# A change to a kernel

A Trainium2 kernel in raw Bass. Each change is traced through the code before it is run; then its result is given, and at the end why.

## The inputs

From the reference program:

~~~python
kernel_name = 'mk_gnn_resnorm_d1_gnn_r32_7b1ed2'
~~~

The reference program's inputs, by name, type and shape:

~~~text
x: float32 [50000, 160]
src: int32 [50000]
dst: int32 [50000]
edge_attr_16: float32 [50000, 16]
edge_attr_4: float32 [50000, 4]
node_vec1: float32 [50000, 1]
L0_gnn_Wfc1: float32 [16, 64]
L0_gnn_Wfc2: float32 [64, 192]
L0_gnn_Wsc0: float32 [64, 64]
L0_gnn_Wsc1: float32 [32, 32]
L0_gnn_Wl1_0: float32 [64, 64]
L0_gnn_Wl1_1: float32 [32, 32]
L0_gnn_Wl2_s: float32 [96, 64]
L0_gnn_Wl2_v: float32 [96, 32]
L0_gnn_Wa: float32 [96, 1]
~~~

## The kernel

This version passes the check below. Parts that the changes do not touch are left out, as marked.

~~~python
from contextlib import ExitStack
import concourse.bass as bass
from concourse import mybir
P = 128
F32 = mybir.dt.float32
I32 = mybir.dt.int32
ALU = mybir.AluOpType
ACT = mybir.ActivationFunctionType
AX_X = mybir.AxisListType.X
MUL0, MUL1 = 64, 32
VEC = 3 * MUL1
D = MUL0 + VEC
FC_IN, FC_H = 16, 64
HID = MUL0 + MUL1
BLOCK = 8
PAIRS = BLOCK // 2
QUAD = 4
GAT_RING = 3
FIRST = 3
GROUP = 4
RING = 4
X_RING = 6
REST = 6
EPS = 1e-5
XW = 1 + D
G_TURNED = MUL1
G_SPREAD = MUL1 + XW
G_Q = 0, G_SPREAD + MUL0 + 1
G_X1 = G_Q[0] + MUL1, G_Q[1] + MUL1
G_A = G_X1[0] + VEC, G_SPREAD + MUL0
G_X0 = G_A[0] + 1
GW = 2 * (G_X1[1] - G_X1[0])
GATE, CNT, LABEL = 0, 1 + D, 2 + D
SW = 2 + D
AW = 3 + D
RCNT, GRA = SW, SW + 1
HALF = 64
WP = 60
WC_ROWS = 3
WINDOW = WC_ROWS * WP
Y_A = MUL1
Y_C = Y_A + 1 + D
YW = Y_C + 1 + MUL0
W_H = 0
W_W = W_H + PAIRS * P
W_E0 = W_W + 2 * P
W_E1 = W_E0 + P
W_YA = W_E1 + P
W_Y1 = W_YA + MUL1 + 1 + MUL0
W_SA = W_Y1 + VEC + 1 + MUL0
W_SB = W_SA + P
WC = W_SB + P
LAST = D - P
def gnn_kernel(nc, turned, spread, x_g, src_t, dst_t, dst_rows, sh_t, ea_t, weights, out):
    NP = turned.shape[0]
    T = src_t.shape[1]
    NB = T // BLOCK
    NQ = T // 2
    NS = T // QUAD
    NG = NP // (P * GROUP)
    NT = NP // P
    EP = T * P
    BASE = EP + WINDOW
    ROWS = NP + P
    EARLY = -(-RING * GROUP * WINDOW // (BLOCK * P))
    FILL = max(f for f in range(1, 9) if ROWS // P % f == 0)
    CH = 4
    assert NB > 2 * FIRST and NG // RING > 2 and NG % 2 == 0 and T <= 512 and NT < CH * P
    inv8, inv32 = MUL0 ** -0.5, MUL1 ** -0.5
    inv96 = HID ** -0.5
    inv_fc = FC_H ** -0.5
    rows = nc.dram_tensor("rows", [BASE + ROWS, AW], F32, kind="Internal").ap()
    starts_dram = nc.dram_tensor("starts_dram", [CH * P], F32, kind="Internal").ap()
    with ExitStack() as ctx:
        def sb(name, shape, dt=F32):
            return ctx.enter_context(nc.sbuf_tensor(name, shape, dt))
        def sem(name):
            return ctx.enter_context(nc.semaphore(name))
        ps = ctx.enter_context(nc.psum_tensor("ps", [P, 8, 512], F32))
        wt = sb("wt", [P, WC])
# ... lines 81 to 90 left out
        eas = sb("eas", [P, NB, P])
# ... lines 92 to 114 left out
        g_same = sb("g_same", [P, P])
        g_junk = sb("g_junk", [P, P])
        g_later = sb("g_later", [P, 1])
        g_spare = sb("g_spare", [P, 1])
        g_moved = sb("g_moved", [P, 1])
        g_row = sb("g_row", [P, 1], I32)
        g_sum = sb("g_sum", [P, AW])
        g_label = sb("g_label", [P, ROWS // P])
        gat = sb("gat", [P, GAT_RING * 2, GW])
        sha = sb("sha", [P, 4, QUAD, 4])
        qprod = sb("qprod", [P, QUAD, 3, MUL1])
        t_sb = sb("t_sb", [P, 2, 3, 2, P])
        h_sb = sb("h_sb", [P, 2, 2, P])
        e_sb = sb("e_sb", [P, 2, 4 * P])
        mid = sb("mid", [P, 2, 2, 2, 2, P])
        z = sb("z", [P, 2, 2, 1 + D])
        msg = sb("msg", [P, BLOCK, AW])
        xin = sb("xin", [P, X_RING, GROUP, XW])
        win = sb("win", [P, RING, 2, WC_ROWS, AW])
# ... lines 134 to 149 left out
        def scratch(tile, first, dims, dt=F32):
            flat = tile[:].rearrange("p g k w -> p (g k w)")[:, first:first + dims[0] * dims[1]]
            return flat.bitcast(dt).rearrange("p (a b) -> p a b", b=dims[1])
        below = scratch(fin, 0, (CH, T))
        seq = scratch(res, 0, (2, T), I32)
        greater = scratch(res, 2 * T, (1, T)).squeeze(1)
        picked = scratch(res, 3 * T, (CH, P), I32)
        picked_below = scratch(res, 3 * T + CH * P, (CH, P))
        t_ps = ps[:, 0:2, 0:3 * P].rearrange("p k (c e) -> p k c e", e=P)
        h_ps = ps[:, 0:2, 3 * P:4 * P]
        e_ps = ps[:, 2:4, :]
        w_ps = ps[:, 4:6, :]
        y_ps = ps[:, 6:8, 0:YW]
        heads_ps = ps[:, 6:8, YW:YW + T // 2]
        wrong_ps = ps[0:1, 6, YW + T // 2:YW + T // 2 + 1]
        g_ps = ps[:, 7, 0:SW]
        xt_ps = ps[:, 0:2, :].rearrange("p c (k e) -> p (c k) e", e=P)
        agg_ps = [ps[:, n:n + 2, :].rearrange("p c (k e) -> p (c k) e", k=2) for n in (2, 6)]
        sca_ps = ps[:, 4, :].rearrange("p (k w) -> p k w", k=GROUP)
        scb_ps = ps[:, 5, 0:P].rearrange("p (k w) -> p k w", k=GROUP)
        srcs_in = sem("srcs_in")
        tables_in = sem("tables_in")
        rest_in = sem("rest_in")
        weights_in = sem("weights_in")
        order_in = sem("order_in")
# ... lines 175 to 214 left out
        t_out = sem("t_out")
        h_out = sem("h_out")
        e_ready = sem("e_ready")
        e_out = [sem(f"e_out{t}") for t in range(2)]
# ... lines 219 to 224 left out
        msg_ready = [sem(f"msg_ready{t}") for t in range(2)]
# ... lines 226 to 262 left out
        block = ctx.enter_context(nc.Block())
        def edge_steps(step, between={}):
            for d in range(NS + 3):
                step(d)
                if d in between:
                    between[d]()
        def alive(d, behind):
            return 0 <= d - behind < NS
        def node_steps(engine, step):
            for g in range(NG + 8):
                step(g // RING, g % RING)
        def group_alive(i, b, behind):
            return not isinstance(i, int) or 0 <= RING * i + b - behind < NG
        def group_has(i, b, behind):
            return not isinstance(i, int) or RING * i + b - behind >= 0
        def groups(i, b, behind=0):
            return RING * i + (b - behind + 1)
        def side(h):
            return slice(h * HALF, h * HALF + WP)
        def block_rows(ap, first):
            return ap[bass.ds(first * P, P), :]
        @block.sync
        def _(sp):
# ... lines 286 to 289 left out
            sp.dma_start(srcs[:], src_t).then_inc(srcs_in, 16)
            sp.dma_start(wt[:], weights).then_inc(weights_in, 16)
            sp.dma_start(ea_all[:, first[1]], ea_t[:, first[1]]).then_inc(weights_in, 16)
            sp.dma_start(sh_all[:, first[0]], sh_t[:, first[0]]).then_inc(tables_in, 16)
# ... lines 294 to 298 left out
            for n in range(2):
                sp.dma_start(seq[:, n, :], dst_rows[n:n + EP].rearrange("(p k) -> p k", p=P)
                             ).then_inc(order_in, 16)
            sp.wait_ge(gathered[BLOCK - 1], 16)
            sp.dma_start(sh_all[:, rest], sh_t[:, rest]).then_inc(rest_in, 16)
            for n in range(REST):
                part = slice((2 + (NB - 2) * n // REST) * P, (2 + (NB - 2) * (n + 1) // REST) * P)
                sp.dma_start(ea_all[:, part], ea_t[:, part]).then_inc(rest_in, 16)
            sp.wait_ge(pads_ready, 1)
            sp.dma_start(rows[EP:BASE, :].rearrange("(p c) w -> p (c w)", c=WC_ROWS),
                         pads[:].rearrange("p c w -> p (c w)")).then_inc(pads_out, 16)
            def store_messages(i):
                for half in range(2):
                    sp.wait_ge(msg_ready[1], PAIRS * i + (2 * half + 2))
                    sp.dma_start(
                        rows[bass.ds(i * (BLOCK * P) + half * (4 * P), 4 * P), :].rearrange(
                            "(p n) w -> p (n w)", n=4),
                        msg[:, 4 * half:4 * half + 4, :].rearrange("p n w -> p (n w)")
                    ).then_inc(messages_out[half], 16)
            store_messages(0)
            sp.wait_ge(starts_ready, 1)
            with nc.allow_non_contiguous_dma("one number of each tile of nodes, once"):
                sp.dma_start(starts_dram.rearrange("(c p o) -> p c o", p=P, o=1),
                             starts[:].unsqueeze(2)).then_inc(starts_out, 16)
            sp.wait_ge(starts_out, 16)
            sp.dma_start(start_row[:], starts_dram.rearrange("(o n) -> o n", o=1)
                         ).then_inc(starts_in, 16)
            def load_nodes(g):
                n = g % X_RING
                sp.dma_start(xin[:, n].rearrange("p k w -> p (k w)"), block_rows(x_g, g)
                             ).then_inc(x_in[n], 16)
# ... lines 330 to 348 left out
            with sp.If(is_general != 0):
                store_messages(NB - 1)
                for half in range(2):
                    sp.wait_ge(messages_out[half], 16 * NB)
                sp.wait_ge(pads_out, 16)
                sp.wait_ge(zeros_set, 2)
# ... lines 355 to 363 left out
                def load_tile(t):
                    sp.dma_start(g_msg[:], rows[bass.ds(t * P, P), :]).then_inc(g_loaded, 16)
                    sp.dma_start(g_dst[:], dst_rows[bass.ds(t * P, P)].partition_broadcast(P)
                                 ).then_inc(g_loaded, 16)
# ... lines 368 to 374 left out
            with sp.Else():
                for half in range(2):
                    sp.wait_ge(messages_out[half], 16 * EARLY)
                for b in range(RING):
                    load_windows(0, b)
                store_messages(NB - 1)
                for half in range(2):
                    sp.wait_ge(messages_out[half], 16 * NB)
                sp.wait_ge(pads_out, 16)
            def step(i, b):
                if group_alive(i, b, 0):
                    if group_has(i, b, RING):
                        load_windows(i, b)
                    if group_has(i, b, RING) and group_alive(i, b, RING - X_RING):
                        sp.wait_ge(pre_ready, groups(i, b, RING))
                        sp.wait_ge(ra_ready, groups(i, b, RING))
                        load_nodes(RING * (i - 1) + b + X_RING)
                if b % 2 == 1 and group_alive(i, b, 8):
                    sp.wait_ge(fin_ready, groups(i, b, 8))
                    sp.dma_start(block_rows(out, i * (RING // 2) + (b - 9) // 2),
                                 fin[:, b - 1:b + 1].rearrange("p g k w -> p (g k w)")
                                 ).then_inc(stored[b // 2], 16)
# ... lines 397 to 400 left out
        def _(pool):
            nc.gpsimd.memset(ident[:], 0.0).then_inc(consts_set, 1)
            nc.gpsimd.memset(msg[:, :, CNT], 1.0).then_inc(consts_ready, 1)
            nc.gpsimd.memset(ones[:], 1.0).then_inc(consts_ready, 1)
            nc.gpsimd.memset(eps[:], EPS).then_inc(consts_ready, 1)
# ... lines 406 to 410 left out
            def more_constants():
# ... lines 412 to 430 left out
                nc.gpsimd.affine_select(out=later_mask[:], in_=later_mask[:],
                                        compare_op=ALU.is_gt, fill=0.0, base=0,
                                        pattern=[[1, P]], channel_multiplier=-1
                                        ).then_inc(mask_ready, 1)
            def step(d):
                if not alive(d, 0):
                    return
                for k in range(2):
                    slot = d % GAT_RING * 2 + k
                    if d >= GAT_RING:
                        pool.wait_ge(t_ready, 2 * (d - GAT_RING) + k + 1)
                    pool.sem_inc(gather_go, 1)
                    for t, of, first in ((0, turned, G_TURNED), (1, spread, G_SPREAD)):
                        tile = QUAD * d + 2 * k + t
                        pool.indirect_dma_start(
                            out=gat[:, slot, first:first + of.shape[1]], out_offset=None, in_=of,
                            in_offset=bass.IndirectOffsetOnAxis(ap=srcs[:, tile:tile + 1], axis=0)
                        ).then_inc(gathered[2 * slot + t], 16)
            def find_windows():
                pool.wait_ge(at_tile_i_ready, 1)
                for c in range(CH):
                    pool.indirect_dma_start(
                        out=picked[:, c, :], out_offset=None,
                        in_=dst_rows.rearrange("(t p) -> t p", p=P),
                        in_offset=bass.IndirectOffsetOnAxis(ap=at_tile_i[:, c:c + 1], axis=0)
                    ).then_inc(picked_in, 16)
            edge_steps(step, {0: more_constants, 3: find_windows})
            pool.wait_ge(prepared, 1)
            with pool.If(pool.value_load(general_i[0:1, 0:1], min_val=0, max_val=1) != 0):
                with pool.Fori(0, T) as t:
# ... lines 461 to 463 left out
                    pool.indirect_dma_start(
                        out=rows, out_offset=bass.IndirectOffsetOnAxis(ap=g_row[:, 0:1], axis=0),
                        in_=g_sum[:], in_offset=None, compute_op=ALU.add).then_inc(g_added, 16)
            def step(i, b):
                b0, b3 = b % 2, (b - 3) % 2
                if group_alive(i, b, 0):
                    n = (RING * i + b) % X_RING
                    pool.wait_ge(x_in[n], 16 * ((RING * i + b) // X_RING + 1))
                    if group_has(i, b, 2):
                        pool.wait_ge(xt_ready, groups(i, b, 2))
                    nc.gpsimd.tensor_tensor(
                        xa[:, b0, GROUP, :].rearrange("p (k w) -> p k w", k=GROUP),
                        xin[:, n, :, 1 + P:XW],
                        xin[:, n, :, 0:1].broadcast_to([P, GROUP, LAST]), ALU.mult)
                    nc.gpsimd.tensor_tensor(
                        xa[:, b0, 0:GROUP, :], xin[:, n, :, 1:1 + P],
                        xin[:, n, :, 0:1].broadcast_to([P, GROUP, P]), ALU.mult
                    ).then_inc(xa_ready, 1)
                    pool.wait_ge(win_in[b], 16 * GROUP * (i + 1))
                    if group_has(i, b, 2):
                        pool.wait_ge(hot_ready, groups(i, b, 2))
                    nc.gpsimd.tensor_tensor(
                        lab[:, b0], win[:, b, :, :, LABEL],
                        tile_base[:, bass.ds((RING * i + b) * 2, 2)].unsqueeze(2)
                        .broadcast_to([P, 2, WC_ROWS]), ALU.subtract).then_inc(lab_ready, 1)
                if group_alive(i, b, 3):
                    slot = (b - 3) % RING
                    pool.wait_ge(agg_ready, groups(i, b, 3))
                    pool.wait_ge(pre_ready, groups(i, b, 3))
                    if group_has(i, b, 3 + RING):
                        pool.wait_ge(fin_ready, groups(i, b, 3 + RING))
                    nc.gpsimd.tensor_tensor(res[:, slot], agg[:, b3], pre[:, b3], ALU.add
                                            ).then_inc(res_ready, 1)
            node_steps(pool, step)
        @block.tensor
        def _(pe):
            pe.wait_ge(weights_in, 32)
            pe.wait_ge(consts_ready, 4)
            pe.wait_ge(wy_ready, 8)
            def turn(q, k):
                p = 2 * q + k
                row = q % 2 * 2 + k
                if p >= 2:
                    pe.wait_ge(h_out, p - 1)
                    pe.wait_ge(t_out, p - 1)
                nc.tensor.matmul(h_ps[:, k], wt[:, W_H + row * P:W_H + (row + 1) * P],
                                 eas[:, q // 2, :], start=True, stop=True)
                pe.wait_ge(q_ready, q + 1)
                slot = q % GAT_RING * 2 + k
                nc.tensor.transpose(t_ps[:, k, 0, :], gat[:, slot, G_X0:G_X0 + P], ident[:])
                for t in range(2):
                    last = nc.tensor.transpose(t_ps[:, k, 1 + t, :],
                                               gat[:, slot, G_Q[t]:G_Q[t] + P], ident[:])
                last.then_inc(t_ready, 1)
            def weigh(q):
                b = q % 2
                pe.wait_ge(t_out, 2 * q + 2)
                if q >= 1:
                    for t in range(2):
                        pe.wait_ge(e_out[t], q)
                for t in range(2):
                    nc.tensor.matmul(e_ps[:, t, 2 * P:4 * P], wt[:, W_E1:W_E1 + P],
                                     t_sb[:, b, 1 + t].rearrange("p k e -> p (k e)"),
                                     start=True, stop=True)
                for t in range(2):
                    half = slice(t * MUL0, (t + 1) * MUL0)
                    last = nc.tensor.matmul(e_ps[:, t, 0:2 * P], wt[half, W_E0:W_E0 + P],
                                            t_sb[half, b, 0].rearrange("p k e -> p (k e)"),
                                            start=True, stop=True)
                last.then_inc(e_ready, 1)
                pe.wait_ge(h_out, 2 * q + 2)
                if q >= 1:
                    for t in range(2):
                        pe.wait_ge(mid_ready[t], q)
                for c in range(2):
                    w = W_W + c * P
                    for t in range(2):
                        half = slice(t * FC_H, (t + 1) * FC_H)
                        last = nc.tensor.matmul(w_ps[:, t, 2 * c * P:2 * (c + 1) * P],
                                                wt[half, w:w + P],
                                                h_sb[half, b].rearrange("p k e -> p (k e)"),
                                                start=True, stop=True)
                last.then_inc(w_ready, 1)
            def combine(q, k):
                p = 2 * q + k
                if p == 0:
                    pe.wait_ge(heads_out, 2)
                for t in range(2):
                    pe.wait_ge(mid_ready[t], q + 1)
                    if p >= 1:
                        pe.wait_ge(msg_ready[t], p)
                    nc.tensor.matmul(y_ps[:, t, 0:W_Y1 - W_YA], mid[:, q % 2, t, 0, k, :],
                                     wy[:, 0:W_Y1 - W_YA], start=True, stop=True)
                    nc.tensor.matmul(y_ps[:, t, W_Y1 - W_YA:YW], mid[:, q % 2, t, 1, k, :],
                                     wy[:, W_Y1 - W_YA:W_SA - W_YA],
                                     start=True, stop=True).then_inc(y_ready[t], 1)
            def step(d):
                if alive(d, 3):
                    combine(d - 3, 0)
                if alive(d, 0):
                    for k in range(2):
                        turn(d, k)
                if alive(d, 3):
                    combine(d - 3, 1)
                if alive(d, 1):
                    weigh(d - 1)
            def spread_heads():
                pe.wait_ge(heads_ready, 1)
                for n in range(2):
                    last = nc.tensor.matmul(heads_ps[:, n, :], ones[0:1, :],
                                            heads[:, n * (T // 2):(n + 1) * (T // 2)],
                                            start=True, stop=True)
                last.then_inc(heads_spread, 1)
                pe.wait_ge(wrong_ready, 1)
                nc.tensor.matmul(wrong_ps, wrong[:], ones[:, 0:1], start=True,
                                 stop=True).then_inc(wrong_summed, 1)
            def wait_rest():
                pe.wait_ge(rest_in, 16 + 16 * REST)
            edge_steps(step, {1: spread_heads, 3: wait_rest})
            pe.wait_ge(prepared, 1)
            with pe.If(pe.value_load(general_i[0:1, 0:1], min_val=0, max_val=1) != 0):
                with pe.Fori(0, T) as t:
                    pe.wait_ge(g_same_ready, t + 1)
                    nc.tensor.matmul(g_ps, g_same[:], g_msg[:, 0:SW], start=True,
                                     stop=True).then_inc(g_summed, 1)
            def step(i, b):
                if group_alive(i, b, 0):
                    if group_has(i, b, 1):
                        pe.wait_ge(xt_out, groups(i, b, 1))
                    pe.wait_ge(xa_ready, groups(i, b))
                    for k in range(GROUP + 1):
                        last = nc.tensor.transpose(xt_ps[:, k, :], xa[:, b % 2, k, :], ident[:])
                    last.then_inc(xt_ready, 1)
                if group_alive(i, b, 1):
                    b1 = (b - 1) % 2
                    pe.wait_ge(hot_ready, groups(i, b, 1))
                    if group_has(i, b, 3):
                        pe.wait_ge(agg_ready, groups(i, b, 3))
                    for k in range(2):
                        for c in range(WC_ROWS):
                            for h in range(2):
                                last = nc.tensor.matmul(
                                    agg_ps[b1][:, 2 * h + k, 0:SW], hot[side(h), b1, k, c, :],
                                    win[side(h), (b - 1) % RING, k, c, 0:SW],
                                    start=c == 0, stop=c == WC_ROWS - 1)
                    last.then_inc(agg_done, 1)
                    pe.wait_ge(xt_out, groups(i, b, 1))
                    if group_has(i, b, 2):
                        pe.wait_ge(pre_ready, groups(i, b, 2))
                    for k in range(GROUP):
                        nc.tensor.matmul(sca_ps[:, k, :], xt[:, b1, k, :],
                                         wy[:, W_SA - W_YA:W_SB - W_YA], start=True, stop=True)
                    last = nc.tensor.matmul(scb_ps.rearrange("p k w -> p (k w)"),
                                            xt[:, b1, GROUP, :],
                                            wy[:, W_SB - W_YA:WC - W_YA], start=True, stop=True)
                    last.then_inc(sc_ready, 1)
            for t in range(2):
                pe.wait_ge(msg_ready[t], NQ)
            node_steps(pe, step)
        @block.scalar
        def _(act):
            act.wait_ge(consts_ready, 4)
            nc.scalar.activation(std[:, 0, 0:1], eps[:], ACT.Silu).then_inc(table_ready, 1)
            def take_turned(q, k):
                p, b = 2 * q + k, q % 2
                act.wait_ge(t_ready, p + 1)
                if q >= 2:
                    act.wait_ge(w_ready, q - 1)
                    act.wait_ge(e_ready, q - 1)
                nc.scalar.activation(h_sb[:, b, k, :], h_ps[:, k], ACT.Silu,
                                     scale=FC_IN ** -0.5).then_inc(h_out, 1)
                nc.scalar.activation(t_sb[:, b, :, k, :], t_ps[:, k], ACT.Copy).then_inc(t_out, 1)
            def take_second(q, k):
                p = 2 * q + k
                for t in range(2):
                    act.wait_ge(y_ready[t], p + 1)
                    if p >= 2:
                        act.wait_ge(msg_ready[t], p - 1)
                    nc.scalar.activation(z[:, k, t, 0:1 + MUL0], y_ps[:, t, Y_C:YW],
                                         ACT.Copy).then_inc(zc_ready[t], 1)
            def step(d):
                if alive(d, 3):
                    take_second(d - 3, 0)
                if alive(d, 0):
                    for k in range(2):
                        take_turned(d, k)
                if alive(d, 3):
                    take_second(d - 3, 1)
                if alive(d, 1):
                    q = d - 1
                    act.wait_ge(e_ready, q + 1)
                    for t in range(2):
                        if q >= 1:
                            act.wait_ge(mid_ready[t], q)
                        nc.scalar.activation(e_sb[:, t, :], e_ps[:, t], ACT.Copy
                                             ).then_inc(e_out[t], 1)
            edge_steps(step)
            def step(i, b):
                b0, b1 = b % 2, (b - 1) % 2
                if group_alive(i, b, 5):
                    past = (b - 5) % RING
                    act.wait_ge(stats_ready, groups(i, b, 5))
                    if group_has(i, b, 5 + RING):
                        act.wait_ge(rstd_ready, groups(i, b, 5 + RING))
                    else:
                        act.wait_ge(table_ready, 1)
                    nc.scalar.activation(std[:, past], stats[:, past, :, 2], ACT.Sqrt,
                                         scale=1.0 / D, bias=eps[:, 0:1]).then_inc(std_ready, 1)
                if group_alive(i, b, 0):
                    act.wait_ge(xt_ready, groups(i, b))
                    if group_has(i, b, 2):
                        act.wait_ge(sc_ready, groups(i, b, 2))
                    nc.scalar.activation(xt[:, b0, 0:GROUP].rearrange("p k e -> p (k e)"),
                                         ps[:, 0, :], ACT.Copy)
                    nc.scalar.activation(xt[:, b0, GROUP], xt_ps[:, GROUP, :], ACT.Copy
                                         ).then_inc(xt_out, 1)
                if group_alive(i, b, 2):
                    act.wait_ge(coef_ready, groups(i, b, 2))
                    if group_has(i, b, 4):
                        act.wait_ge(res_ready, groups(i, b, 4))
                    for k in range(GROUP):
                        last = nc.scalar.activation(agg[:, b0, k, :], agg_ps[b0][:, k, 1:1 + D],
                                                    ACT.Copy, scale=coef[:, b0, k:k + 1])
                    last.then_inc(agg_ready, 1)
                if group_alive(i, b, 5):
                    act.wait_ge(shift_ready, groups(i, b, 5))
                    if past % 2 == 0 and group_has(i, b, 5 + RING):
                        act.wait_ge(stored[past // 2], 16 * (i + (b - 5 - past) // RING))
                    for k in range(GROUP):
                        last = nc.scalar.activation(fin[:, past, k, :], res[:, past, k, :],
                                                    ACT.Identity, bias=shift[:, past, k:k + 1],
                                                    scale=rstd[:, past, k:k + 1])
                    last.then_inc(fin_ready, 1)
            node_steps(act, step)
        @block.vector
        def _(dve):
            dve.wait_ge(weights_in, 32)
            nc.vector.tensor_scalar(wy[:, 0:W_Y1 - W_YA], wt[:, W_YA:W_Y1], inv_fc * inv8 * inv96,
                                    None, ALU.mult).then_inc(wy_ready, 1)
            nc.vector.tensor_scalar(wy[0:MUL1, W_Y1 - W_YA:W_SA - W_YA], wt[0:MUL1, W_Y1:W_SA],
                                    inv_fc * inv32 * inv96 * 3 ** -0.5, None,
                                    ALU.mult).then_inc(wy_ready, 1)
            for m in range(3):
                part = slice((m + 1) * MUL1, (m + 2) * MUL1)
                nc.vector.tensor_scalar(wy[part, W_Y1 - W_YA:W_SA - W_YA], wt[part, W_Y1:W_SA],
                                        inv_fc * inv32 * inv96, None,
                                        ALU.mult).then_inc(wy_ready, 1)
            nc.vector.tensor_scalar(wy[0:MUL0, W_SA - W_YA:W_SB - W_YA], wt[0:MUL0, W_SA:W_SB],
                                    inv8, None, ALU.mult).then_inc(wy_ready, 1)
            nc.vector.tensor_scalar(wy[MUL0:P, W_SA - W_YA:W_SB - W_YA], wt[MUL0:P, W_SA:W_SB],
                                    inv32, None, ALU.mult).then_inc(wy_ready, 1)
            nc.vector.tensor_scalar(wy[:, W_SB - W_YA:WC - W_YA], wt[:, W_SB:WC], inv32,
                                    None, ALU.mult).then_inc(wy_ready, 1)
            dve.wait_ge(tables_in, 32)
            nc.vector.tensor_copy(dsts[:], dsts_i[:]).then_inc(dsts_ready, 1)
            dve.wait_ge(consts_ready, 4)
            dve.wait_ge(dsts_ready, 1)
            def slots(q):
                return slice(q % GAT_RING * 2, q % GAT_RING * 2 + 2)
            def prepare(q):
                ring = q % 4
                for n in range(QUAD):
                    dve.wait_ge(gathered[q % GAT_RING * QUAD + n], 16 * (q // GAT_RING + 1))
                if q >= 4:
                    dve.wait_ge(msg_ready[1], 2 * (q - 4) + 2)
                step = G_A[1] - G_A[0]
                a = gat[:, slots(q), G_A[0]:G_A[0] + 2 * step].rearrange(
                    "p k (t w) -> p k t w", t=2)[:, :, :, 0:1]
                nc.vector.tensor_tensor(
                    sha[:, ring].rearrange("p (k t) m -> p k t m", t=2),
                    shs[:, QUAD * q:QUAD * (q + 1), :].rearrange("p (k t) m -> p k t m", t=2),
                    a.broadcast_to([P, 2, 2, 4]), ALU.mult).then_inc(sha_ready, 1)
                tiles = gat[:, slots(q), :].rearrange("p k (t w) -> p (k t) w", t=2)
                if q >= 1:
                    dve.wait_ge(q_ready, q)
                dve.wait_ge(sha_ready, q + 1)
                nc.vector.tensor_tensor(
                    qprod[:],
                    tiles[:, :, G_X1[0]:G_X1[0] + VEC].rearrange("p t (m u) -> p t m u", m=3),
                    sha[:, ring, :, 1:4].unsqueeze(3).broadcast_to([P, QUAD, 3, MUL1]),
                    ALU.mult).then_inc(qprod_ready, 1)
                dve.wait_ge(qprod_ready, q + 1)
                nc.vector.tensor_reduce(tiles[:, :, G_Q[0]:G_Q[0] + MUL1],
                                        qprod[:].rearrange("p t m u -> p t u m"), AX_X,
                                        ALU.add).then_inc(q_ready, 1)
            def multiply(q, t):
                dve.wait_ge(w_ready, q + 1)
                dve.wait_ge(e_out[t], q + 1)
                if q >= 2:
                    dve.wait_ge(y_ready[t], 2 * (q - 2) + 2)
                nc.vector.tensor_tensor(
                    mid[:, q % 2, t].rearrange("p c k e -> p (c k e)"), w_ps[:, t], e_sb[:, t],
                    ALU.mult).then_inc(mid_ready[t], 1)
            def label(q):
                half = slice(q % 2 * QUAD, (q % 2 + 1) * QUAD)
                if q >= 2:
                    dve.wait_ge(messages_out[q % 2], 16 * (q // 2))
                nc.vector.tensor_copy(msg[:, half, LABEL], dsts[:, QUAD * q:QUAD * (q + 1)]
                                      ).then_inc(label_ready, 1)
            def finish(q, k):
                p, ring = 2 * q + k, q % 4
                for t in range(2):
                    n = 2 * k + t
                    dve.wait_ge(zc_ready[t], p + 1)
                    if p >= 2:
                        dve.wait_ge(msg_ready[t], p - 1)
                    nc.vector.tensor_tensor(
                        z[:, k, t, 1 + MUL0:].rearrange("p (m v) -> p m v", m=3),
                        y_ps[:, t, 0:MUL1].unsqueeze(1).broadcast_to([P, 3, MUL1]),
                        sha[:, ring, n, 1:4].unsqueeze(2).broadcast_to([P, 3, MUL1]),
                        ALU.mult).then_inc(zb_ready[t], 1)
                    dve.wait_ge(zb_ready[t], p + 1)
                    nc.vector.scalar_tensor_tensor(
                        out=msg[:, q % 2 * QUAD + n, 0:1 + D], in0=y_ps[:, t, Y_A:Y_C],
                        scalar=sha[:, ring, n, 0:1], in1=z[:, k, t, :],
                        op0=ALU.mult, op1=ALU.add).then_inc(msg_ready[t], 1)
            def step(d):
                if alive(d, 2):
                    multiply(d - 2, 0)
                if alive(d, 3):
                    label(d - 3)
                    finish(d - 3, 0)
                if alive(d, 2):
                    multiply(d - 2, 1)
                if alive(d, 3):
                    finish(d - 3, 1)
                if alive(d, -1):
                    prepare(d + 1)
            def prepare_order():
                dve.wait_ge(order_in, 48)
                nc.vector.tensor_copy(heads[:], heads_i[:]).then_inc(heads_ready, 1)
                nc.vector.tensor_tensor(greater, seq[:, 0, :], seq[:, 1, :],
                                        ALU.is_gt).then_inc(greater_ready, 1)
                dve.wait_ge(iotas_set, 7)
                for ap in (column, tile_base, bound, node_base, g_label, g_spare):
                    nc.vector.tensor_copy(ap[:], ap[:].bitcast(I32)).then_inc(iotas_ready, 1)
                dve.wait_ge(greater_ready, 1)
                nc.vector.tensor_reduce(wrong[:], greater, AX_X, ALU.add
                                        ).then_inc(wrong_ready, 1)
            def prepare_tiles():
                dve.wait_ge(heads_spread, 1)
                dve.wait_ge(wrong_summed, 1)
# ... lines 806 to 821 left out
                nc.vector.tensor_copy(at_tile_i[:], at_tile[:]).then_inc(at_tile_i_ready, 1)
            def clear():
                nc.vector.memset(zeros[:], 0.0).then_inc(zeros_set, 1)
                nc.vector.memset(g_sum[:], 0.0).then_inc(zeros_set, 1)
            def prepare_starts():
                dve.wait_ge(picked_in, 16 * CH)
                nc.vector.tensor_tensor(picked_below, picked,
                                        bound[:].unsqueeze(2).broadcast_to([P, CH, P]),
                                        ALU.is_lt).then_inc(picked_below_ready, 1)
                dve.wait_ge(picked_below_ready, 1)
                nc.vector.tensor_reduce(in_tile[:], picked_below, AX_X, ALU.add
                                        ).then_inc(in_tile_ready, 1)
                dve.wait_ge(in_tile_ready, 1)
                nc.vector.scalar_tensor_tensor(out=starts[:], in0=at_tile[:], scalar=float(P),
                                               in1=in_tile[:], op0=ALU.mult, op1=ALU.add
                                               ).then_inc(starts_ready, 1)
# ... lines 838 to 853 left out
                nc.vector.tensor_tensor(moved_start[:], node_base[:], start_row[:, 0:NT],
                                        ALU.subtract).then_inc(moved_start_ready, 1)
                dve.wait_ge(general_ready, 1)
                nc.vector.tensor_copy(general_i[:], general[:])
                dve.wait_ge(moved_start_ready, 1)
                nc.vector.scalar_tensor_tensor(out=start_i[:], in0=moved_start[:],
                                               scalar=general[:, 0:1],
                                               in1=start_row[:, 0:NT], op0=ALU.mult, op1=ALU.add
                                               ).then_inc(prepared, 1)
            def wait_rest():
                dve.wait_ge(rest_in, 16 + 16 * REST)
            prepare(0)
            edge_steps(step, {0: prepare_order, 1: prepare_tiles, 2: wait_rest, 3: clear,
                              4: prepare_starts, 6: prepare_flag})
            dve.wait_ge(prepared, 1)
            with dve.If(dve.value_load(general_i[0:1, 0:1], min_val=0, max_val=1) != 0):
                dve.wait_ge(mask_ready, 1)
                dve.wait_ge(zeros_set, 2)
                with dve.Fori(0, T) as t:
                    dve.wait_ge(g_loaded, 32 * t + 32)
                    nc.vector.tensor_scalar(g_same[:], g_dst[:], g_msg[:, LABEL:AW], None,
                                            ALU.is_equal).then_inc(g_same_ready, 1)
# ... lines 876 to 893 left out
            def take_stats(b, c):
                return nc.vector.bn_stats(
                    stats[:, b, 2 * c:2 * c + 2, :].rearrange("p k n -> p (k n)"),
                    res[:, b, 2 * c:2 * c + 2, :].rearrange("p k w -> p w k"))
            def step(i, b):
                b0, past = b % 2, (b - 5) % RING
                if group_alive(i, b, 2):
                    nodes = (RING * i + b - 2) % X_RING
                    g = groups(i, b, 2)
                    dve.wait_ge(agg_done, g)
                    nc.vector.tensor_scalar(cnt[:, b0], agg_ps[b0][:, :, CNT], 1.0, None,
                                            ALU.max).then_inc(cnt_ready, 1)
                    dve.wait_ge(sc_ready, g)
                    if group_has(i, b, 4):
                        dve.wait_ge(res_ready, groups(i, b, 4))
                    for sc, n, w in ((sca_ps, 0, P), (scb_ps, P, LAST)):
                        last = nc.vector.tensor_tensor(
                            pre[:, b0, :, n:n + w], sc, xin[:, nodes, :, 1 + n:1 + n + w],
                            ALU.add)
                    last.then_inc(pre_ready, 1)
                    dve.wait_ge(cnt_ready, g)
                    nc.vector.reciprocal(agg_ps[b0][:, :, RCNT], cnt[:, b0]
                                         ).then_inc(rcnt_ready, 1)
                if group_alive(i, b, 4):
                    dve.wait_ge(res_ready, groups(i, b, 4))
                    if group_has(i, b, 4 + RING):
                        dve.wait_ge(shift_ready, groups(i, b, 4 + RING))
                    take_stats(b, 0)
                if group_alive(i, b, 2):
                    dve.wait_ge(rcnt_ready, g)
                    nc.vector.tensor_tensor(ra[:, b0], agg_ps[b0][:, :, RCNT], xin[:, nodes, :, 0],
                                            ALU.mult).then_inc(ra_ready, 1)
                if group_alive(i, b, 4):
                    take_stats(b, 1).then_inc(stats_ready, 1)
                if group_alive(i, b, 2):
                    dve.wait_ge(ra_ready, g)
                    nc.vector.tensor_tensor(agg_ps[b0][:, :, GRA], agg_ps[b0][:, :, GATE],
                                            ra[:, b0], ALU.mult).then_inc(gra_ready, 1)
                if group_alive(i, b, 5):
                    dve.wait_ge(std_ready, groups(i, b, 5))
                    if group_has(i, b, 5 + RING):
                        dve.wait_ge(fin_ready, groups(i, b, 5 + RING))
                    nc.vector.reciprocal(rstd[:, past], std[:, past]).then_inc(rstd_ready, 1)
                if group_alive(i, b, 2):
                    dve.wait_ge(gra_ready, g)
                    nc.vector.tensor_tensor(coef[:, b0], agg_ps[b0][:, :, GRA], ra[:, b0],
                                            ALU.mult).then_inc(coef_ready, 1)
                if group_alive(i, b, 0):
                    dve.wait_ge(lab_ready, groups(i, b))
                    if group_has(i, b, 2):
                        dve.wait_ge(agg_done, groups(i, b, 2))
                    nc.vector.tensor_tensor(
                        hot[:, b0].rearrange("p k c e -> p (k c) e"),
                        column[:].unsqueeze(1).broadcast_to([P, 2 * WC_ROWS, P]),
                        lab[:, b0].rearrange("p k c -> p (k c)").unsqueeze(2)
                        .broadcast_to([P, 2 * WC_ROWS, P]), ALU.is_equal).then_inc(hot_ready, 1)
                if group_alive(i, b, 5):
                    dve.wait_ge(rstd_ready, groups(i, b, 5))
                    nc.vector.scalar_tensor_tensor(
                        out=shift[:, past], in0=stats[:, past, :, 1], scalar=-1.0,
                        in1=rstd[:, past], op0=ALU.mult, op1=ALU.mult
                    ).then_inc(shift_ready, 1)
            node_steps(dve, step)
def pack_weights(np, Wfc1, Wfc2, Wsc0, Wsc1, Wl1_0, Wl1_1, Wl2_s, Wl2_v, Wa):
    w = np.zeros((P, WC), np.float32)
    for pair in range(PAIRS):
        for s in range(2):
            row = (2 * pair + s) * FC_IN
            col = W_H + pair * P + s * FC_H
            w[row:row + FC_IN, col:col + FC_H] = Wfc1
    for s in range(2):
        half = slice(s * MUL0, (s + 1) * MUL0)
        rows = slice(s * FC_H, (s + 1) * FC_H)
        w[rows, W_W:W_W + P] = Wfc2[:, 0:P]
        col = W_W + P
        w[rows, col:col + MUL1] = Wfc2[:, P + MUL1:]
        for m in range(3):
            w[rows, col + (m + 1) * MUL1:col + (m + 2) * MUL1] = Wfc2[:, P:P + MUL1]
        for c in range(2):
            w[half, W_E0 + c * MUL0:W_E0 + (c + 1) * MUL0] = Wl1_0
    w[MUL0:P, W_YA:W_YA + MUL1] = Wl2_v[:MUL0]
    w[0:MUL0, W_YA + MUL1] = Wa[:MUL0, 0]
    w[0:MUL0, W_YA + MUL1 + 1:W_Y1] = Wl2_s[:MUL0]
    for m in range(3):
        part = slice((m + 1) * MUL1, (m + 2) * MUL1)
        w[part, W_E1 + part.start:W_E1 + part.stop] = Wl1_1
        w[part, W_Y1 + m * MUL1:W_Y1 + (m + 1) * MUL1] = Wl2_v[MUL0:]
    w[0:MUL1, W_E1:W_E1 + MUL1] = Wl1_1
    w[0:MUL1, W_Y1 + VEC] = Wa[MUL0:, 0]
    w[0:MUL1, W_Y1 + VEC + 1:W_SA] = Wl2_s[MUL0:]
    w[0:MUL0, W_SA:W_SA + MUL0] = Wsc0
    for n in range(2):
        part = slice(MUL0 + n * MUL1, MUL0 + (n + 1) * MUL1)
        w[part, W_SA + part.start:W_SA + part.stop] = Wsc1
    for n in range(4):
        part = slice(n * MUL1, (n + 1) * MUL1)
        w[part, W_SB + part.start:W_SB + part.stop] = Wsc1
    return w
def by_component(v):
    return v.reshape(-1, MUL1, 3).transpose(0, 2, 1).reshape(-1, VEC)
def unpack(out):
    out = out.reshape(-1, P, 2 * GROUP, D).transpose(0, 2, 1, 3).reshape(-1, D).copy()
    out[:, MUL0:] = out[:, MUL0:].reshape(-1, 3, MUL1).transpose(0, 2, 1).reshape(-1, VEC)
    return out
def kernel(x, src, dst, edge_attr_16, edge_attr_4, node_vec1, **weights):
    import numpy as np
    import concourse.bacc as bacc
    from concourse.bass_utils import run_bass_kernel_spmd
    x, src, dst, ea, sh, a = (np.asarray(v) for v in
                              (x, src, dst, edge_attr_16, edge_attr_4, node_vec1))
    named = {k.removeprefix("L0_gnn_"): np.asarray(v) for k, v in weights.items()}
    N, E = x.shape[0], src.shape[0]
    NP = (N // (2 * GROUP * P) + 1) * 2 * GROUP * P
    T = -(-E // (BLOCK * P)) * BLOCK
    EP = T * P
    def rows(v, n, fill=0):
        return np.concatenate([v, np.full((n - v.shape[0],) + v.shape[1:], fill, v.dtype)])
    def tiles(v):
        v = v.reshape(T // 4, P, 4, -1).transpose(1, 0, 2, 3)
        return np.ascontiguousarray(v).reshape(P, -1)
    def by_group(v, n):
        return np.ascontiguousarray(v.reshape(-1, n, P, v.shape[1]).transpose(0, 2, 1, 3)
                                    ).reshape(v.shape[0] // n, -1)
    dst_p = rows(dst, EP, NP - 1)
    x0, x1 = x[:, :MUL0], by_component(x[:, MUL0:])
    gap = np.zeros((N, MUL1), x.dtype)
    arrays = {
        "turned": rows(np.concatenate([x1, a, x0], 1), NP),
        "spread": rows(np.concatenate([x0, a, gap, x1], 1), NP),
        "x_g": by_group(rows(np.concatenate([a, x0, x1], 1), NP), GROUP),
        "src_t": tiles(rows(src, EP)),
        "dst_t": tiles(dst_p),
        "dst_rows": rows(dst, EP + P, NP - 1),
        "sh_t": tiles(rows(sh, EP)),
        "ea_t": np.ascontiguousarray(
            rows(ea, EP).reshape(T // BLOCK, 2, P, 4, FC_IN).transpose(1, 3, 4, 0, 2)
        ).reshape(P, T // BLOCK * P),
        "weights": pack_weights(np, **named),
    }
    nc = bacc.Bacc("TRN2", target_bir_lowering=False, num_devices=1)
    args = [nc.dram_tensor(name, v.shape, mybir.dt.from_np(v.dtype), kind="ExternalInput").ap()
            for name, v in arrays.items()]
    out = nc.dram_tensor("out", (NP // (2 * GROUP), 2 * GROUP * D), F32, kind="ExternalOutput").ap()
    gnn_kernel(nc, *args, out)
    r = run_bass_kernel_spmd(nc, [arrays], core_ids=[0])
    return unpack(r.results[0]["out"])[:N]
~~~

## The check

Each version is built for the chip and then run in the instruction-level simulator with its race detector on. The run must end, and the outputs must be finite and agree with the reference within bounds. A version can fail by a data race, a semaphore race, a deadlock, NaN or inf, wrong values, a read of memory that it has not written, or a refusal by the build. The simulator fills memory that was never written with NaN and refuses most reads of bytes that still belong to an earlier tile. The race detector takes semaphore waits and drains, with what follows from them, as order. Queue order serves between TensorE's matmuls and transposes, except in the row-tile case below; on another engine it does not order a compute instruction's write after an earlier compute instruction's read, whatever the distance. It also counts as data races, when nothing orders them, two engines on one PSUM bank and 32-partition quadrant, reads included; two matmuls from different row tiles of one tiling mode into one bank and quadrant; and two Pool instructions in which different Q7 cores both read or both write the same 16 partitions, the cores being counted from each operand's start partition. A wait on an engine's compute instruction covers its earlier compute instructions. Most reads of SBUF or PSUM bytes last written under another tensor's name are refused, padding included.

## Change 1, to the kernel above

~~~diff
--- before.py
+++ after.py
@@ -15,7 +15,9 @@
 BLOCK = 8
 PAIRS = BLOCK // 2
 QUAD = 4
-GAT_RING = 3
+GAT_RING = 4
+SHA_RING = 6
+AHEAD = 2
 FIRST = 3
 GROUP = 4
 RING = 4
@@ -42,7 +44,7 @@
 Y_C = Y_A + 1 + D
 YW = Y_C + 1 + MUL0
 W_H = 0
-W_W = W_H + PAIRS * P
+W_W = W_H + 2 * P
 W_E0 = W_W + 2 * P
 W_E1 = W_E0 + P
 W_YA = W_E1 + P
@@ -121,7 +123,7 @@
         g_sum = sb("g_sum", [P, AW])
         g_label = sb("g_label", [P, ROWS // P])
         gat = sb("gat", [P, GAT_RING * 2, GW])
-        sha = sb("sha", [P, 4, QUAD, 4])
+        sha = sb("sha", [P, SHA_RING, QUAD, 4])
         qprod = sb("qprod", [P, QUAD, 3, MUL1])
         t_sb = sb("t_sb", [P, 2, 3, 2, P])
         h_sb = sb("h_sb", [P, 2, 2, P])
@@ -159,7 +161,7 @@
         h_ps = ps[:, 0:2, 3 * P:4 * P]
         e_ps = ps[:, 2:4, :]
         w_ps = ps[:, 4:6, :]
-        y_ps = ps[:, 6:8, 0:YW]
+        y_ps = [ps[:, n:n + 2, 0:YW] for n in (2, 6)]
         heads_ps = ps[:, 6:8, YW:YW + T // 2]
         wrong_ps = ps[0:1, 6, YW + T // 2:YW + T // 2 + 1]
         g_ps = ps[:, 7, 0:SW]
@@ -500,14 +502,16 @@
             pe.wait_ge(weights_in, 32)
             pe.wait_ge(consts_ready, 4)
             pe.wait_ge(wy_ready, 8)
+            def first_layer(q):
+                if q >= 1:
+                    pe.wait_ge(h_out, 2 * q)
+                    pe.wait_ge(t_out, 2 * q)
+                for k in range(2):
+                    half = slice(k * 4 * FC_IN, (k + 1) * 4 * FC_IN)
+                    w = W_H + q % 2 * P
+                    nc.tensor.matmul(h_ps[:, k], wt[half, w:w + P], eas[half, q // 2, :],
+                                     start=True, stop=True)
             def turn(q, k):
-                p = 2 * q + k
-                row = q % 2 * 2 + k
-                if p >= 2:
-                    pe.wait_ge(h_out, p - 1)
-                    pe.wait_ge(t_out, p - 1)
-                nc.tensor.matmul(h_ps[:, k], wt[:, W_H + row * P:W_H + (row + 1) * P],
-                                 eas[:, q // 2, :], start=True, stop=True)
                 pe.wait_ge(q_ready, q + 1)
                 slot = q % GAT_RING * 2 + k
                 nc.tensor.transpose(t_ps[:, k, 0, :], gat[:, slot, G_X0:G_X0 + P], ident[:])
@@ -518,10 +522,11 @@
             def weigh(q):
                 b = q % 2
                 pe.wait_ge(t_out, 2 * q + 2)
-                if q >= 1:
-                    for t in range(2):
+                for t in range(2):
+                    if q >= 2:
+                        pe.wait_ge(msg_ready[t], 2 * (q - 2) + 1)
+                    if q >= 1:
                         pe.wait_ge(e_out[t], q)
-                for t in range(2):
                     nc.tensor.matmul(e_ps[:, t, 2 * P:4 * P], wt[:, W_E1:W_E1 + P],
                                      t_sb[:, b, 1 + t].rearrange("p k e -> p (k e)"),
                                      start=True, stop=True)
@@ -545,26 +550,28 @@
                                                 start=True, stop=True)
                 last.then_inc(w_ready, 1)
             def combine(q, k):
-                p = 2 * q + k
-                if p == 0:
+                p, y = 2 * q + k, y_ps[k]
+                if p == 1:
                     pe.wait_ge(heads_out, 2)
                 for t in range(2):
                     pe.wait_ge(mid_ready[t], q + 1)
-                    if p >= 1:
-                        pe.wait_ge(msg_ready[t], p)
-                    nc.tensor.matmul(y_ps[:, t, 0:W_Y1 - W_YA], mid[:, q % 2, t, 0, k, :],
+                    if k == 0:
+                        pe.wait_ge(e_out[t], min(q + 2, NS))
+                    elif q >= 1:
+                        pe.wait_ge(msg_ready[t], p - 1)
+                    nc.tensor.matmul(y[:, t, 0:W_Y1 - W_YA], mid[:, q % 2, t, 0, k, :],
                                      wy[:, 0:W_Y1 - W_YA], start=True, stop=True)
-                    nc.tensor.matmul(y_ps[:, t, W_Y1 - W_YA:YW], mid[:, q % 2, t, 1, k, :],
+                    nc.tensor.matmul(y[:, t, W_Y1 - W_YA:YW], mid[:, q % 2, t, 1, k, :],
                                      wy[:, W_Y1 - W_YA:W_SA - W_YA],
                                      start=True, stop=True).then_inc(y_ready[t], 1)
             def step(d):
-                if alive(d, 3):
-                    combine(d - 3, 0)
                 if alive(d, 0):
-                    for k in range(2):
+                    first_layer(d)
+                for k in range(2):
+                    if alive(d, 0):
                         turn(d, k)
-                if alive(d, 3):
-                    combine(d - 3, 1)
+                    if alive(d, 3):
+                        combine(d - 3, k)
                 if alive(d, 1):
                     weigh(d - 1)
             def spread_heads():
@@ -639,16 +646,14 @@
                     act.wait_ge(y_ready[t], p + 1)
                     if p >= 2:
                         act.wait_ge(msg_ready[t], p - 1)
-                    nc.scalar.activation(z[:, k, t, 0:1 + MUL0], y_ps[:, t, Y_C:YW],
+                    nc.scalar.activation(z[:, k, t, 0:1 + MUL0], y_ps[k][:, t, Y_C:YW],
                                          ACT.Copy).then_inc(zc_ready[t], 1)
             def step(d):
-                if alive(d, 3):
-                    take_second(d - 3, 0)
-                if alive(d, 0):
-                    for k in range(2):
+                for k in range(2):
+                    if alive(d, 0):
                         take_turned(d, k)
-                if alive(d, 3):
-                    take_second(d - 3, 1)
+                    if alive(d, 3):
+                        take_second(d - 3, k)
                 if alive(d, 1):
                     q = d - 1
                     act.wait_ge(e_ready, q + 1)
@@ -721,11 +726,13 @@
             def slots(q):
                 return slice(q % GAT_RING * 2, q % GAT_RING * 2 + 2)
             def prepare(q):
-                ring = q % 4
+                ring = q % SHA_RING
+                if q == 2 * BLOCK // QUAD:
+                    dve.wait_ge(rest_in, 16 + 16 * REST)
                 for n in range(QUAD):
                     dve.wait_ge(gathered[q % GAT_RING * QUAD + n], 16 * (q // GAT_RING + 1))
-                if q >= 4:
-                    dve.wait_ge(msg_ready[1], 2 * (q - 4) + 2)
+                if q >= SHA_RING:
+                    dve.wait_ge(msg_ready[1], 2 * (q - SHA_RING) + 2)
                 step = G_A[1] - G_A[0]
                 a = gat[:, slots(q), G_A[0]:G_A[0] + 2 * step].rearrange(
                     "p k (t w) -> p k t w", t=2)[:, :, :, 0:1]
@@ -761,7 +768,7 @@
                 nc.vector.tensor_copy(msg[:, half, LABEL], dsts[:, QUAD * q:QUAD * (q + 1)]
                                       ).then_inc(label_ready, 1)
             def finish(q, k):
-                p, ring = 2 * q + k, q % 4
+                p, ring, y = 2 * q + k, q % SHA_RING, y_ps[k]
                 for t in range(2):
                     n = 2 * k + t
                     dve.wait_ge(zc_ready[t], p + 1)
@@ -769,12 +776,12 @@
                         dve.wait_ge(msg_ready[t], p - 1)
                     nc.vector.tensor_tensor(
                         z[:, k, t, 1 + MUL0:].rearrange("p (m v) -> p m v", m=3),
-                        y_ps[:, t, 0:MUL1].unsqueeze(1).broadcast_to([P, 3, MUL1]),
+                        y[:, t, 0:MUL1].unsqueeze(1).broadcast_to([P, 3, MUL1]),
                         sha[:, ring, n, 1:4].unsqueeze(2).broadcast_to([P, 3, MUL1]),
                         ALU.mult).then_inc(zb_ready[t], 1)
                     dve.wait_ge(zb_ready[t], p + 1)
                     nc.vector.scalar_tensor_tensor(
-                        out=msg[:, q % 2 * QUAD + n, 0:1 + D], in0=y_ps[:, t, Y_A:Y_C],
+                        out=msg[:, q % 2 * QUAD + n, 0:1 + D], in0=y[:, t, Y_A:Y_C],
                         scalar=sha[:, ring, n, 0:1], in1=z[:, k, t, :],
                         op0=ALU.mult, op1=ALU.add).then_inc(msg_ready[t], 1)
             def step(d):
@@ -787,8 +794,8 @@
                     multiply(d - 2, 1)
                 if alive(d, 3):
                     finish(d - 3, 1)
-                if alive(d, -1):
-                    prepare(d + 1)
+                if alive(d, -AHEAD):
+                    prepare(d + AHEAD)
             def prepare_order():
                 dve.wait_ge(order_in, 48)
                 nc.vector.tensor_copy(heads[:], heads_i[:]).then_inc(heads_ready, 1)
@@ -860,10 +867,9 @@
                                                scalar=general[:, 0:1],
                                                in1=start_row[:, 0:NT], op0=ALU.mult, op1=ALU.add
                                                ).then_inc(prepared, 1)
-            def wait_rest():
-                dve.wait_ge(rest_in, 16 + 16 * REST)
-            prepare(0)
-            edge_steps(step, {0: prepare_order, 1: prepare_tiles, 2: wait_rest, 3: clear,
+            for q in range(AHEAD):
+                prepare(q)
+            edge_steps(step, {0: prepare_order, 1: prepare_tiles, 2: clear,
                               4: prepare_starts, 6: prepare_flag})
             dve.wait_ge(prepared, 1)
             with dve.If(dve.value_load(general_i[0:1, 0:1], min_val=0, max_val=1) != 0):
@@ -956,11 +962,12 @@
             node_steps(dve, step)
 def pack_weights(np, Wfc1, Wfc2, Wsc0, Wsc1, Wl1_0, Wl1_1, Wl2_s, Wl2_v, Wa):
     w = np.zeros((P, WC), np.float32)
-    for pair in range(PAIRS):
-        for s in range(2):
-            row = (2 * pair + s) * FC_IN
-            col = W_H + pair * P + s * FC_H
-            w[row:row + FC_IN, col:col + FC_H] = Wfc1
+    for k in range(2):
+        for q in range(2):
+            for s in range(2):
+                row = ((k * 2 + q) * 2 + s) * FC_IN
+                col = W_H + q * P + s * FC_H
+                w[row:row + FC_IN, col:col + FC_H] = Wfc1
     for s in range(2):
         half = slice(s * MUL0, (s + 1) * MUL0)
         rows = slice(s * FC_H, (s + 1) * FC_H)
@@ -1026,7 +1033,7 @@
         "dst_rows": rows(dst, EP + P, NP - 1),
         "sh_t": tiles(rows(sh, EP)),
         "ea_t": np.ascontiguousarray(
-            rows(ea, EP).reshape(T // BLOCK, 2, P, 4, FC_IN).transpose(1, 3, 4, 0, 2)
+            rows(ea, EP).reshape(T // BLOCK, 2, P, 2, 2, FC_IN).transpose(3, 1, 4, 5, 0, 2)
         ).reshape(P, T // BLOCK * P),
         "weights": pack_weights(np, **named),
     }
~~~

### Trace

1. The hunks in order.
 - `GAT_RING` 3→4; new `SHA_RING = 6` and `AHEAD = 2`.
 - `W_W = W_H + 2 * P` shortens `wt`.
 - `sha` gets six slots.
 - `y_ps` becomes a pair: banks 2,3 for k=0 and banks 6,7 for k=1.
 - `first_layer` takes the h matmuls out of `turn`, in 64-row halves.
 - `weigh` gains `msg_ready` waits.
 - `combine` gets new waits per k, and PE and ACT steps are reordered.
 - `prepare` gets a `rest_in` wait and a `sha` wait with the new ring; `finish` uses the new views.
 - DVE prepares two quads ahead, `wait_rest` goes, `clear` moves to 2.
 - `pack_weights` and `ea_t` are laid out anew.

2. Host layout. Edge tiles are `T // 4, P, 4`, so a block is (quad, p, n) with n = 2k+s. The reshape `T // BLOCK, 2, P, 2, 2, FC_IN` with `transpose(3, 1, 4, 5, 0, 2)` gives row ((k*2+quad)*2+s)*16. `pack_weights` uses `((k * 2 + q) * 2 + s) * FC_IN` and column `W_H + q * P + s * FC_H`. For q=5, k=1, PE reads rows 64..127 of columns 128..255: rows 96..127 hold Wfc1 for s=0,1 and rows 64..95 are zero. The s=0 output lands on partitions 0..63, as `h_sb[half]` expects. Values hold.

3. `first_layer` operands. Both operands start at partition 0 or 64, K=64, matching the form `wt[half, w:w + P]` with `h_sb[half, b]`; N=128. Do two row tiles meet in a bank? k=0 writes bank 0 columns 384..511, k=1 bank 1. Bank 0 only ever sees row tile 0 and bank 1 only row tile 64; the other writers there are full-height transposes. No cross-tile pair exists. In `weigh` the halves go by t into banks 2/3 and 4/5, also separate; `agg_ps` index 2h+k puts h on its own bank.

4. Banks 0,1 against ACT. `first_layer(q)` waits `h_out` and `t_out` at 2q, so both slots of q-1 have been read. ACT reads bank 0 after `t_ready` 2q+1, while PE next writes bank 1 in `turn(q, 1)`. ACT touches bank 1 only after `t_ready` 2q+2. `turn` lost its own h_out/t_out waits; the ones in `first_layer` are at least as strong. PE completes matmuls in program order per the Trainium skill's TensorE page, so `t_ready` covers the h matmul.

5. Banks 2,3 shared by e and y. YW = 258 columns, e uses 512. PE step d: y(d-3,0), later `weigh(d-1)`.
 Can y(q,0) overwrite an unread e? The latest e is of quad q+1; `pe.wait_ge(e_out[t], min(q + 2, NS))` waits until ACT copied quads 0..q+1 for that t. At q=0 the value is 2. At q=NS-1 it is NS, and weigh(NS) does not exist.
 Can e(q) overwrite an unread y? The latest y is of q-2; the wait is `2 * (q - 2) + 1`, exactly finish(q-2, 0), whose last instruction is DVE's last read of that bank and follows `zc_ready`, ACT's read. For q=2 the value is 1. Quads 0 and 1 precede any y: y(0,0) is in step 3. Both directions close, per t and hence per bank.

6. ACT and DVE on one y bank. `finish` waits `zc_ready[t]` p+1 before its first read of y for t, so ACT has left that bank. The other k lies in other banks.

7. Banks 6,7. y(q,1) waits `msg_ready[t]` p-1 = 2q, the count after finish(q-1,1). At q=0 no wait is needed for y, but `heads_ps` and `wrong_ps` live there; `if p == 1: pe.wait_ge(heads_out, 2)` moved to the first user of these banks. The increments lie in the left-out part of `prepare_tiles`; the same wait still stands before the first y write into these banks.

8. The gather ring. Gather d waits `t_ready` 2*(d-4)+k+1 for d≥4. That transpose followed `q_ready`, behind DVE's reads and its write into `G_Q`, so both readers are done. DVE waits `16 * (q // GAT_RING + 1)`; q=4 uses sems 0..3 at 32, q=3 sems 12..15 at 16. The declaration of `gathered` is left out; its length is not guessed. `gathered[BLOCK - 1]` is sem 7, quad 1, slot 3, as earlier.

9. `sha`. At step d DVE runs finish(d-3), then prepare(d+2): five quads live, six slots. For q=6 the wait is `msg_ready[1]` 2, finish(0,1), issued in step 3, and prepare(6) is in step 4. `qprod` keeps its `q_ready` wait. finish's read follows `sha_ready`, awaited in `prepare`.

10. Late inputs. Quads 0..3 use the first two blocks. The old DVE wait stood before step 3, whose prepare was q=4; the new one is inside prepare(4), now at step 2. PE keeps its own wait after step 3, before `first_layer(4)` reads eas block 2. SP issues the rest loads after quad 1's gathers, which depend on no DVE work, so no cycle.

11. Start-up deadlock. prepare(0), prepare(1) need gathers 0 and 1; gather 1 follows `more_constants` (partly left out). In the old code prepare(1) also preceded `prepare_order`, so no wait there can newly hang on it. prepare(2) precedes `prepare_order`, and gather 2 follows gather 1 directly. prepare(3) at step 1 needs gather 3, issued before `find_windows` with no t_ready wait. prepare(4) needs gather 4, behind `find_windows`, which waits `at_tile_i_ready` from `prepare_tiles`, after DVE step 1. `prepare_tiles` needs `spread_heads` after PE step 1, which needs no `q_ready` above 2. No cycle.

12. Steady-state deadlock, step d. PE: turn(d,0) needs prepare(d), DVE step d-2. combine(d-3,0) needs `e_out` d-1 from ACT step d-1, needing weigh(d-2) and multiply(d-3), both step d-1. ACT takes turned(d,0), then second(d-3,0); DVE finish(d-3,0) follows; PE weigh(d-1) waits it. DVE multiply(d-2) before it needs weigh(d-2) and `e_out` d-1, earlier. prepare(d+2) needs turn(d-2). `mid` reuse waits y_ready of q-2. Everything points backward.

13. Tail. `alive(d, -AHEAD)` stops at d+2 = NS-1. Node phase: PE waits `msg_ready[t]` NQ = 2*NS, so both y pairs, and e before them, are read before `agg_ps` takes banks 2,3 and 6,7. The general branch writes bank 7 after g_same, which follows all messages stored. Moving `clear` earlier affects only `zeros` and `g_sum`, signalled by `zeros_set`; their memsets have no reader earlier in the printed code.

14. Space: gat +4128 B, sha +128 B, wt -1024 B per partition; the total cannot be formed, growth is about 3 KiB.

15. Weighing: no printed line fails. The riskiest access is e(q) written over y(q-2,0) in banks 2,3, closed by `pe.wait_ge(msg_ready[t], 2 * (q - 2) + 1)`, and the reverse by the `e_out` wait. The remaining doubt is the unseen length of `gathered` and the space. The forecast is a pass.

Verdict before the run: it passes the check (chance of passing: 87 in 100).

### Result

The version failed with a data race.

~~~text
PsumBankConflict: PSUM bank conflict (core 0): PE WRITE(ps) and the earlier Activation READ(ps) both use PSUM bank 2, partitions 0-31, and nothing orders them: the earlier instruction is Activation instruction #974 and engine PE is only synchronized with Activation instructions through #973.
Prior Instruction I-16149 : ACT Activation wait:S[msg_ready0]>=191 out=[dt.float32@z_set:[[644, 128], [1, 65]]] in=[dt.float32@ps_set+1217:[[4096, 128], [1, 65]], 0, 1, 0] func=ActivationFunctionType.Copy  update:S[zc_ready0]++1
Current Instruction I-10754 :  PE Matmult wait:S[e_out0]>=98 out=[dt.float32@ps_set+1024:[[4096, 128], [1, 97]]] in=[dt.float32@wy_set:[[514, 128], [1, 97]], dt.float32@mid_set+1024:[[2048, 128], [1, 128]]] start_tensor_calc=True stop_tensor_calc=True tile_size=(128, 128) tile_position=(0, 0) 
~~~

## Trying a fix

The PE matmul writes offset 1024, `y[:, 0, 0:97]` of `combine(q, 0)`. The Activation reads 1217 = 1024 + `Y_C`, and its 191 is p-1, so it is `take_second(96, 0)`. PE's wait of 98 cannot be q=96, whose y precedes that read; it is q=97 with NS=98, since `min(q + 2, NS)` caps 99. The change's k=0 arm dropped the `msg_ready` wait and orders y only after e. Earlier quads were covered indirectly: `weigh(q + 1)` had waited for `2 * (q - 1) + 1` messages. `weigh(98)` does not exist, so y(97,0) may overwrite unread y(96,0), in bank 3 as well. Each t needs the wait for `finish(q - 1, 0)`, count 2q-1 = p-1, beside the `e_out` wait. Placing it in `combine` protects the actual overwrite for both k; the k=1 arm already has that count.

~~~diff
--- before.py
+++ after.py
@@ -558,5 +558,5 @@
                     if k == 0:
                         pe.wait_ge(e_out[t], min(q + 2, NS))
-                    elif q >= 1:
+                    if q >= 1:
                         pe.wait_ge(msg_ready[t], p - 1)
                     nc.tensor.matmul(y[:, t, 0:W_Y1 - W_YA], mid[:, q % 2, t, 0, k, :],
~~~

For q=97, k=0 the wait becomes 193, raised by `finish(96, 0)` after both its reads and after `zc_ready`, so ACT and DVE have left the bank. For earlier quads `weigh(q + 1)` already waited for the same count, so no new cycle arises; at the tail finish(96,0) depends only on earlier work. Space is unchanged. The remaining risk is a fault in the node phase or a left-out line that this stop hid. Chance of passing: 90 in 100.

The patched version passed the check.

The pass confirms the cure for y(97,0) in bank 2; the patched version was not run on a chip. "in bank 3 as well" and "Each t needs the wait" are false: for t=1, `pe.wait_ge(mid_ready[t], q + 1)` waits for `multiply(97, 1)`, which follows `finish(96, 0)` on DVE. That added wait, like those for earlier quads, repeats existing order. Nothing of the change is given up.

## Why change 1 failed

The rule that decides is the check's own, and the Trainium skill's PSUM page says the same: two engines on one PSUM bank and quadrant must be ordered. Before the change, the `if p >= 1:` wait for p in `combine` protected every reuse of y. A chip could be harmed: y(97,0) can overwrite y(96,0) while ACT or DVE still needs it, and PSUM does not arbitrate (not run).

The trace in hindsight. Step 5 went wrong. It tested e against y and y against e, and never y(q,0) against y(q-1,0) in the same bank. It even wrote "At q=NS-1 it is NS, and weigh(NS) does not exist", then closed with "Both directions close". The assumption was that the latest occupant of bank 2 before y(q,0) is always e(q+1). At q=NS-1 it is y(NS-2,0), and the `e_out` wait for NS was already needed one quad earlier, so it orders nothing new.

The printed steps show this: PE runs `combine(d - 3, k)` for two more values of d after the last `weigh(d - 1)`. DVE's `multiply(d - 2, 0)` before `finish(d - 3, 0)` shows that `mid_ready` does not help for t=0; `multiply(d - 2, 1)` after it shows that it does for t=1.

Step 13 looked at the tail for the end of `prepare`, the node phase and the general branch, not for the last two quads of `combine`. Step 15 repeated the omission: the `e_out` wait does close y over an unread e, but "no printed line fails" is false, since y over y stayed open. The patched version passed, so no second fault showed.

To carry over. When two kinds of data alternate in one PSUM bank and a reuse is protected only through the other kind's write, run the trips after that other writer has stopped, and check each writer against its own previous trip.
